# A change to a kernel

A Trainium2 kernel in raw Bass. Each change is traced through the code before it is run; then its result is given, and at the end why.

## The inputs

From the reference program:

~~~python
kernel_name = 'mk_decoder_preln_d1_seqx_r8_e9bd60'
~~~

The reference program's inputs, by name, type and shape:

~~~text
x: float32 [16, 56, 512]
ctx_4096: float32 [16, 1500, 512]
L0_attn_wq: float32 [512, 512]
L0_attn_wk: float32 [512, 128]
L0_attn_wv: float32 [512, 128]
L0_attn_wo: float32 [512, 512]
L0_xattn_Wq_d: float32 [512, 64]
L0_xattn_W_qk: float32 [64, 512]
L0_xattn_Wkv_d: float32 [512, 32]
L0_xattn_Wv_u: float32 [32, 512]
L0_ffn_gate: float32 [8, 16]
L0_ffn_kernel: float32 [512, 512]
L0_ffn_bias: float32 [512]
L0_ffn_lora_A: float32 [16, 32, 512]
L0_ffn_lora_B: float32 [16, 512, 32]
L0_ffn_lora_A_shared: float32 [32, 512]
L0_ffn_lora_B_shared: float32 [512, 32]
~~~

## The kernel

This version passes the check below. Parts that the changes do not touch are left out, as marked.

~~~python
from contextlib import ExitStack
import concourse.bass as bass
from concourse import mybir
F32 = mybir.dt.float32
F32R = mybir.dt.float32r
ALU = mybir.AluOpType
ACT = mybir.ActivationFunctionType
AX = mybir.AxisListType
B, S, D = 16, 56, 512
PAIRS = B // 2
SLOT = 64
CH = D // 128
G, R, HD = 8, 4, 16
H, L = 16, 32
LQ = D // 8
NK = 1500
KT = NK // 4
KC = 125
KG = KT // KC
HN = H * S
HALF = HN // 2
ROWT = HN // 128
KP = NK // 3
PIECES = ROWT * 3
RANK, NL = 32, 16
EPS = 1e-5
NEG = -1e30
PR = 8
STB = 3
GROUPS = 2 * KG
ADDS = 4 * KG - 1
LOOP_BODIES = 2
FIRST_LOOPED, LAST_LOOPED = 1, 6
IDENT_MADE, MASKS_MADE, PADS_MADE, ALL_MADE = 2, 6, 12, 14
PIECES_IN = [3, 3, 3, 3, 0, 0, 0, 3, 3, 3, 3, 0]
STEPS = [
    [("L0", "n"), ("A", "a"), ("N0", "n"), ("M", 2), ("T1", "n")],
    [("CT", "a"), ("M", 1), ("K", "n"), ("M", 2)],
    [("Q1", "n"), ("M", 3)],
    [("S0", "n"), ("M", 1), ("S1", "n"), ("S2", "n"), ("S3", "n")],
    [("MT", "m"), ("SE0", "n"), ("A", "b"), ("SE1", "n"), ("SN0", "n")],
    [("CT", "b"), ("SN1", "n")],
    [("V", "n"), ("P0", "n"), ("P1", "n"), ("P2", "n"), ("P3", "n"), ("XC", "f"), ("M", 2)],
    [("O1", "n"), ("Y", "f"), ("M", 2)],
    [("W1", "n"), ("M", 1), ("DN", "f"), ("N1", "n"), ("YT", "f"), ("M", 1), ("N2", "f")],
    [("T2", "n"), ("CQ", "n"), ("M", 2)],
    [("T3", "f"), ("H0", "n"), ("M", 1), ("H1", "n"), ("F1", "f")],
    [("MT", "o"), ("F2", "f"), ("H2", "n"), ("H3", "n")],
]
BANK = {"A": (0, 1), "T1": 0, "CT": (0, 1), "K": 0, "Q1": 1, "S0": 0, "S1": 1, "S2": 0, "S3": 1, "MT": 1,
        "V": 1, "P0": 0, "P1": 1, "P2": 0, "P3": 1, "O1": 0, "Y": 1, "W1": 0, "DN": 1, "YT": 0,
        "T2": 1, "CQ": 0, "T3": 1, "H0": 0, "H1": 1, "F1": 0, "F2": 0, "H2": 1, "H3": 0}
def steps_of(i, g):
    done = sum(PIECES_IN[g // GROUPS * GROUPS:g + 1])
    done += sum(w for h in range(g // GROUPS * GROUPS, g) for name, w in STEPS[h] if name == "M")
    for name, w in STEPS[g]:
        if name == "M":
            if 2 * i + g // GROUPS < B:
                yield name, range(done, done + w)
            done += w
            continue
        n = {"n": i + 1, "f": i - 1, "a": 2 * i + 1, "b": 2 * i + 2, "m": 2 * i, "o": 2 * i + 1}[w]
        if 0 <= n < (PAIRS if w in "nf" else B):
            yield name, n
def pieces_within(g):
    done = sum(PIECES_IN[g // GROUPS * GROUPS:g])
    done += sum(w for h in range(g // GROUPS * GROUPS, g) for name, w in STEPS[h] if name == "M")
    return range(done, done + PIECES_IN[g])
def decoder_layer(nc, x, ctx_t, wq, wk, wv, wo, wq_d, w_qk, wkv_d, wv_u, gate_t, kern, bias,
                  lora_a, lora_b, lora_as, lora_bs, out):
    with ExitStack() as stack:
        rates = {}
        def sb(name, shape, dt=F32):
            return stack.enter_context(nc.sbuf_tensor(name, shape, dt))
        def bank(name):
            return stack.enter_context(nc.psum_tensor(name, [128, 512], F32))
        def sem(name, per_pair):
            s = stack.enter_context(nc.semaphore(name))
            rates[s.name] = per_pair * LOOP_BODIES
            return s
# ... lines 81 to 96 left out
        acc = sb("acc", [KC, 2, H, 128])
# ... lines 98 to 107 left out
        khat = sb("khat", [128, 2, G, S])
        vhat = sb("vhat", [128, 2, G // 2, 2 * HD])
        cqt = sb("cqt", [96, 128])
        ct_f = sb("ct_f", [128, KT])
        ct_hl = sb("ct_hl", [128, 2, KT], F32R)
        mx_p = sb("mx_p", [128, PIECES])
        nm = sb("nm", [128, ROWT])
        nm_hl = sb("nm_hl", [128, 2, ROWT], F32R)
        m_t = sb("m_t", [2 * ROWT, 128])
        r_den = sb("r_den", [128, H])
        y_t = sb("y_t", [128, H // 4, 128])
        ax_t = sb("ax_t", [96, 128])
        sm = sb("sm", [128, 3, R * G])
        stats = sb("stats", [128, 3, 7])
        mv = sb("mv", [128, 3, 2])
        rstd = sb("rstd", [128, 3, 2])
        ident = sb("ident", [128, 128])
        ones = sb("ones", [128, 1])
        gmask = sb("gmask", [128, G])
        e8 = sb("e8", [128, 8])
        cmask = sb("cmask", [128, S])
        minus_half = sb("minus_half", [128, 1])
        eps_col = sb("eps_col", [128, 1])
        g8 = sb("g8", [128, PAIRS])
        gkron = sb("gkron", [128, PAIRS, 8])
        spare = ctx_sb[:, 1, :, :].rearrange("p c k -> p (c k)")
        lora_raw = [spare[:, 0:2048], spare[:, 2048:4096]]
        lora_eff = [p_ring[0:64, :, :].rearrange("p a b -> p (a b)"),
                    acc[0:64, :, :, :].rearrange("p a h s -> p (a h s)")]
        st_ps = [bank(f"st_ps{n}") for n in range(STB)]
        mx_ps = [bank(f"mx_ps{n}") for n in range(2)]
        pv_ps = bank("pv_ps")
        mi_ps = [bank(f"mi_ps{n}") for n in range(2)]
        a_eff = nc.dram_tensor("a_eff", [PAIRS, D, RANK], F32).ap()
        b_eff = nc.dram_tensor("b_eff", [PAIRS, RANK, D], F32).ap()
# ... lines 143 to 161 left out
        ln = [sem("ln0", 3), sem("ln1", 4), sem("ln2", 5)]
# ... lines 163 to 187 left out
        cq_sb = sem("cq_sb", 1)
        qh_hi = sem("qh_hi", 4)
        qh_lo = sem("qh_lo", 4)
        a_f = sem("a_f", 2)
        a_hi = sem("a_hi", 2)
        a_lo = sem("a_lo", 2)
        ct_sb = sem("ct_sb", 2)
        mt_sb = sem("mt_sb", 2)
        yu_sb = sem("yu_sb", 1)
        r_sb = sem("r_sb", 1)
        t3_sb = sem("t3_sb", 1)
        f1_sb = sem("f1_sb", 1)
        f2_sb = sem("f2_sb", 1)
        def step_bank(name, n):
            b = BANK[name]
            return mi_ps[b[n % 2] if isinstance(b, tuple) else b]
        def lora_bank(q):
            return [*st_ps, *mx_ps, pv_ps][q % 6]
        block = stack.enter_context(nc.Block())
        def counter(at):
            def due(s, count):
                assert count > 0
                return count if at[0] is None else at[0] * rates[s.name] + count
            return due
        def run_bodies(eng, at, body):
            body(0)
            with eng.Fori(0, (LAST_LOOPED - FIRST_LOOPED + 1) // LOOP_BODIES) as rnd:
                at[0] = rnd
                for i in range(FIRST_LOOPED, FIRST_LOOPED + LOOP_BODIES):
                    body(i)
                at[0] = None
            for i in range(LAST_LOOPED + 1, PAIRS + 1):
                body(i)
        @block.sync
        def _(sp):
# ... lines 223 to 225 left out
            def pair_index(n):
                return n if at[0] is None else at[0] * LOOP_BODIES + n
            def batch_index(b):
                return b if at[0] is None else at[0] * (2 * LOOP_BODIES) + b
            def load_x(n):
                if n >= 2:
                    sp.wait_ge(ln[1], due(ln[1], 4 * (n - 2) + 1))
                for h in range(2):
                    dma(x_sb[h * SLOT:h * SLOT + S, n % 2, :], x[pair_index(n), h]).then_inc(x_in[n % 2], 16)
            def load_ctx(b):
                if b >= 2:
                    sp.wait_ge(ps["A"], due(ps["A"], b - 1))
                dma(ctx_sb[:, b % 2, :, :],
                    ctx_t[batch_index(b)].rearrange("(p c) k -> p c k", c=CH)).then_inc(ctx_in[b % 2], 16)
            def load_ab(n):
                dma(a_sb[:, :, 0:RANK],
                    a_eff[pair_index(n)].rearrange("(c p) r -> p c r", p=128)).then_inc(ab_in, 16)
                dma(b_sb[0:RANK, :], b_eff[pair_index(n)]).then_inc(ab_in, 16)
            def spread_ct(b):
                for part, dst in ((0, 0), (1, L), (0, 2 * L)):
                    if dst == 0:
                        sp.wait_ge(a_hi, due(a_hi, b + 1))
                    if dst == L:
                        sp.wait_ge(a_lo, due(a_lo, b + 1))
                    for t in range(4):
                        dma(c_st[dst:dst + L, b % 4, t * KT:(t + 1) * KT].bitcast(F32),
                            ct_hl[t * L:(t + 1) * L, part, :].bitcast(F32)).then_inc(cst_in[b % 4], 16)
            def spread_m(b):
                sp.wait_ge(mt_sb, due(mt_sb, b + 1))
                for part in range(2):
                    dma(q_st[96 + part:97 + part, b // 2 % 2, b % 2, :].bitcast(F32)
                        .rearrange("a (j p) -> a j p", p=128),
                        m_t[part * ROWT:(part + 1) * ROWT, :]).then_inc(m_in[b % 2], 16)
            def store_y(n):
                sp.wait_ge(f2_sb, due(f2_sb, n + 1))
                for h in range(2):
                    dma(out[pair_index(n), h], x3n[h * SLOT:h * SLOT + S, :]).then_inc(y_out, 16)
# ... lines 263 to 305 left out
            run_bodies(sp, at, body)
            sp.wait_ge(y_out, due(y_out, 32 * PAIRS + 16))
        @block.tensor
        def _(pe):
# ... lines 310 to 312 left out
            def four_transposes(bank_, src):
                for c in range(4):
                    last = pe.transpose(bank_[:, c * 128:(c + 1) * 128], src[:, c * 128:(c + 1) * 128], ident[:, :])
                return last
            def step(name, n, i=0, g=0):
                if name == "M":
                    for p in n:
                        maxima(2 * i + g // GROUPS, p)
                if name not in BANK:
                    return
                o = step_bank(name, n)
                slot = n % 2
                if name == "T1":
                    if n:
                        pe.wait_ge(qh_lo, due(qh_lo, 4 * n))
                    pe.wait_ge(ln[0], due(ln[0], 3 * n + 3))
                    last = four_transposes(o, xn)
                elif name == "K":
                    pe.wait_ge(t1_sb, due(t1_sb, n + 1))
                    for c in range(CH):
                        last = mm(o[:, 0:128], wk_sb[:, c, :], xnt[:, c, :], start=(c == 0), stop=(c == CH - 1))
                elif name == "V":
                    if n:
                        pe.wait_ge(mt_sb, due(mt_sb, 2 * n - 1))
                    for c in range(CH):
                        last = mm(o[:, 0:128], xnt[:, c, :], wv_sb[:, c, :], start=(c == 0), stop=(c == CH - 1))
                elif name == "Q1":
                    if n:
# ... lines 341 to 355 left out
                elif name in ("P0", "P1", "P2", "P3"):
# ... lines 357 to 363 left out
                    if r >= 2:
                        pe.wait_ge(pt_sb, due(pt_sb, 4 * n + r - 1))
                    last = four_transposes(o, p1[:, r * G:(r + 1) * G, :].rearrange("p g k -> p (g k)"))
                elif name == "O1":
                    pe.wait_ge(pt_sb, due(pt_sb, 4 * n + 4))
                    for b in range(2):
                        for g in range(G // 2):
                            last = mm(o[g * 32:(g + 1) * 32, b * 256:(b + 1) * 256], vhat[:, b, g, :],
                                      p1t[:, g, :, b * SLOT:(b + 1) * SLOT], start=True, stop=True)
                elif name == "W1":
                    pe.wait_ge(o1_sb, due(o1_sb, n + 1))
                    for r in range(R):
                        last = mm(o[:, :], qt[:, r, :], wo_sb[:, r, :], start=(r == 0), stop=(r == R - 1))
                elif name == "T2":
                    if n >= 2:
                        pe.wait_ge(r_sb, due(r_sb, n - 1))
                    pe.wait_ge(ln[1], due(ln[1], 4 * n + 4))
                    last = four_transposes(o, xn)
                elif name == "CQ":
                    if n >= 2:
                        pe.wait_ge(ln[2], due(ln[2], 5 * n - 9))
                    pe.wait_ge(t2_sb, due(t2_sb, n + 1))
                    for c in range(CH):
                        last = mm(o[0:LQ, 0:128], wqd_sb[:, c, :], xnt[:, c, :], start=(c == 0), stop=(c == CH - 1))
                elif name in ("H0", "H1", "H2", "H3"):
                    k = int(name[1])
                    if k == 0:
                        pe.wait_ge(cq_sb, due(cq_sb, n + 1))
                    if k == 1 and n >= 2:
                        pe.wait_ge(t3_sb, due(t3_sb, n - 1))
                    if k == 2 and n:
                        pe.wait_ge(mt_sb, due(mt_sb, 2 * n))
                    if k == 2 and n == 0:
                        pe.wait_ge(qh_lo, due(qh_lo, 2))
                    if k == 3 and n < 2:
                        pe.wait_ge(qh_lo, due(qh_lo, 4 * n + 1))
                    if k == 3 and n >= 2:
                        pe.wait_ge(f2_sb, due(f2_sb, n - 1))
                    for h in range(4):
                        head = 4 * k + h
                        last = mm(o[0:96, h * 2 * S:(h + 1) * 2 * S], wqk_sb[:, head, :, :].rearrange("p k l -> p (k l)"),
                                  cqt[:, :].rearrange("p (b s) -> p b s", b=2)[:, :, 0:S], start=True, stop=True)
                elif name == "A":
                    if n % 2:
                        pe.wait_ge(qh_lo, due(qh_lo, 2 * n + 1))
                    elif n:
                        pe.wait_ge(s1_sb, due(s1_sb, 2 * n + 3))
                    pe.wait_ge(ctx_in[slot], due(ctx_in[slot], 16 * (n // 2 + 1)))
                    for c in range(CH):
                        for t in range(4):
                            last = mm(o[t * L:(t + 1) * L, 0:KT], wkv_sb[:, c, :],
                                      ctx_sb[:, slot, c, t * KT:(t + 1) * KT], start=(c == 0), stop=(c == CH - 1))
                elif name == "CT":
                    pe.wait_ge(a_f, due(a_f, n + 1))
                    for k in range(KG):
                        last = pe.transpose(o[0:KC, k * 128:(k + 1) * 128], ct_f[:, k * KC:(k + 1) * KC], ident[:, :])
                elif name == "MT":
                    if n % 2 == 0 and n + 2 < B:
                        pe.wait_ge(s1_sb, due(s1_sb, 2 * n + 8))
                    if n == B - 2:
                        pe.wait_ge(ct_sb, due(ct_sb, B))
                    if n % 2 and n + 1 < B:
                        pe.wait_ge(qh_lo, due(qh_lo, 2 * n + 4))
                    pe.wait_ge(nm_step, due(nm_step, 3 * n + 3))
                    last = pe.transpose(o[0:2 * ROWT, 0:128],
                                        nm_hl[:, :, :].rearrange("p a j -> p (a j)").bitcast(F32), ident[:, :])
                elif name == "Y":
                    if n >= PAIRS - 2:
                        pe.wait_ge(mt_sb, due(mt_sb, B - PAIRS + 1 + n))
                    pe.wait_ge(ox_sb, due(ox_sb, 4 * n + 4))
                    for h in range(H):
                        t, q = h % 4, h // 4
                        last = mm(o[t * 32:(t + 1) * 32, q * 2 * S:(q + 1) * 2 * S], wvu_sb[:, h * L:(h + 1) * L],
                                  ox[:, h, :, :].rearrange("p b s -> p (b s)"), start=True, stop=True)
                elif name == "DN":
                    pe.wait_ge(yu_sb, due(yu_sb, n + 1))
                    pe.wait_ge(acc_done, due(acc_done, 4 * ADDS * (n + 1)))
                    for h in range(H):
                        last = mm(o[:, h:h + 1], acc[:, slot, h, :], ones[0:KC, :], start=True, stop=True)
                elif name == "YT":
                    if n + 2 < PAIRS:
                        pe.wait_ge(ln[1], due(ln[1], 4 * n + 9))
                    elif n + 2 == PAIRS:
                        pe.wait_ge(qh_lo, due(qh_lo, 4 * PAIRS))
                    else:
                        pe.wait_ge(f2_sb, due(f2_sb, n))
                    pe.wait_ge(yu_sb, due(yu_sb, n + 1))
                    last = four_transposes(o, y_t[:, :, :].rearrange("p q s -> p (q s)"))
                elif name == "T3":
                    pe.wait_ge(ln[2], due(ln[2], 5 * n + 5))
                    last = four_transposes(o, x3n)
                elif name == "F1":
                    if n + 2 < PAIRS:
                        pe.wait_ge(qh_lo, due(qh_lo, 4 * n + 9))
                    pe.wait_ge(t3_sb, due(t3_sb, n + 1))
                    pe.wait_ge(ab_in, due(ab_in, 32 * (n + 1)))
                    for c in range(CH):
                        last = mm(o[0:2 * RANK, 0:128], a_sb[:, c, :], xnt[:, c, :],
                                  start=(c == 0), stop=(c == CH - 1))
                elif name == "F2":
                    pe.wait_ge(f1_sb, due(f1_sb, n + 1))
                    for c in range(CH):
                        mm(o[:, :], xnt[:, c, :], kern_sb[:, c, :], start=(c == 0), stop=False)
                    last = mm(o[:, :], ax_t[:, :], b_sb[:, :], start=False, stop=True)
                last.then_inc(ps[name], 1)
            def scores(b, g, t):
                unit = b * 24 + g * 4 + t
                half, k = g // KG, g % KG
                if g == 0 and t == 0:
                    pe.wait_ge(m_in[b % 2], due(m_in[b % 2], 32 * (b // 2 + 1)))
                if unit >= STB:
                    pe.wait_ge(exp_done, due(exp_done, unit - STB + 1))
                mm(st_ps[unit % STB][0:KC, 0:HALF], c_st[:, b % 4, t * KT + k * KC:t * KT + (k + 1) * KC],
                   q_st[:, b // 2 % 2, b % 2, half * HALF:(half + 1) * HALF],
                   start=True, stop=True).then_inc(st_done, 1)
            def sums(b, g):
                half, k = g // KG, g % KG
                pe.wait_ge(exp_done, due(exp_done, b * 24 + g * 4 + 4))
                if g == 0:
                    pe.wait_ge(ct_sb, due(ct_sb, b + 1))
                if k == 0 and b * 2 + half:
                    pe.wait_ge(ox_sb, due(ox_sb, b * 2 + half))
                for t in range(4):
                    unit = b * 24 + g * 4 + t
                    last = mm(pv_ps[t * L:(t + 1) * L, 0:HALF], c_nat[:, b % 4, k, t * L:(t + 1) * L],
                              p_ring[:, unit % PR, :], start=(k == 0), stop=(k == KG - 1))
                last.then_inc(pv_done, 1)
            def maxima(b, p):
                j, k = p // 3, p % 3
                if p == 0:
                    pe.wait_ge(cst_in[b % 4], due(cst_in[b % 4], 16 * 12 * (b // 4 + 1)))
                if k == 0:
                    pe.wait_ge(qh_lo, due(qh_lo, 4 * (b // 2) + ((j + 1) * 128 - 1) // (4 * S) + 1))
                if b * PIECES + p >= 2:
                    pe.wait_ge(red_done, due(red_done, b * PIECES + p - 1))
                mm(mx_ps[(b * PIECES + p) % 2][:, 0:KP], q_st[0:96, b // 2 % 2, b % 2, j * 128:(j + 1) * 128],
                   c_st[0:96, b % 4, k * KP:(k + 1) * KP], start=True, stop=True).then_inc(mx_done, 1)
            def lora_factors():
                pe.wait_ge(raw_in, due(raw_in, 16 * 3))
                pe.wait_ge(dve_c, due(dve_c, 4))
                for q in range(8):
                    if q >= 6:
                        pe.wait_ge(lora_sb, due(lora_sb, q - 5))
                    mm(lora_bank(q)[0:64, :], gkron[:, :, :].rearrange("p i e -> p (i e)"),
                       lora_raw[q // 4][:, q % 4 * 512:(q % 4 + 1) * 512], start=True, stop=True)\
                        .then_inc(lora_ps, 1)
# ... lines 510 to 523 left out
            step("V", 0)
            step("CT", 0)
            lora_factors()
            for name in ("P0", "P1", "P2", "P3", "O1", "W1", "T2", "CQ", "H0", "H1", "H2", "H3"):
                step(name, 0)
            pe.wait_ge(w_ffn, due(w_ffn, 16 * 3))
            pe.wait_ge(y_out, due(y_out, 16))
            pe.wait_ge(lora_sb, due(lora_sb, 8))
            pe.wait_ge(pool_c, due(pool_c, ALL_MADE))
            def body(i):
                for g in range(2 * GROUPS):
                    part, gg = g // GROUPS, g % GROUPS
                    bs, bm = 2 * i - 1 + part, 2 * i + part
                    todo = pieces_within(g) if bm < B else []
                    for t in range(4):
                        if 0 <= bs < B:
                            scores(bs, gg, t)
                        for p in todo[t:t + 1]:
                            maxima(bm, p)
                    bl, gl = (bs, gg - 1) if gg else (bs - 1, GROUPS - 1)
                    if 0 <= bl < B:
                        sums(bl, gl)
                    for name, n in steps_of(i, g):
                        step(name, n, i, g)
            run_bodies(pe, at, body)
        @block.scalar
        def _(act):
            at = [None]
            due = counter(at)
            def copy(dst, src, scale=1.0):
                return act.activation(dst, src, ACT.Copy, scale=scale)
            def step(name, n, i=0, g=0):
                if name == "XC":
                    act.wait_ge(ln[1], due(ln[1], 4 * n + 4))
                    if n + 2 >= PAIRS:
                        act.wait_ge(f2_sb, due(f2_sb, n))
                    copy(x3[:, :], x2_sb[:, n % 2, :]).then_inc(x3_base, 1)
                    return
                if name not in ("T1", "V", "Q1", "P0", "P1", "P2", "P3", "SE0", "SE1", "O1", "T2", "CQ", "H0", "H1", "H2",
                                "H3", "A", "CT", "MT", "Y", "T3", "F1"):
                    return
                if name in ("SE0", "SE1"):
                    k = int(name[2])
                    rows = p1[:, k * 2 * G:(k + 1) * 2 * G, 0:S]
                    act.wait_ge(soft, due(soft, 4 * n + 2 * k + 2))
                    act.activation(rows, rows, ACT.Exp).then_inc(soft_e, 1)
                    return
                o = step_bank(name, n)
                act.wait_ge(ps[name], due(ps[name], n + 1))
                if name == "T1":
                    copy(xnt[:, :, :].rearrange("p c s -> p (c s)"), o[:, :]).then_inc(t1_sb, 1)
                elif name == "V":
                    for b in range(2):
# ... lines 577 to 583 left out
                elif name[0] == "P":
                    copy(p1t[:, :, int(name[1]), :], o[:, :].rearrange("p (g s) -> p g s", g=4)).then_inc(pt_sb, 1)
                elif name == "O1":
                    copy(qt[:, :, :].rearrange("p r (b s) -> p b r s", b=2),
                         o[:, :].rearrange("p (b r s) -> p b r s", b=2, r=R)).then_inc(o1_sb, 1)
                elif name == "T2":
                    copy(xnt[:, :, :].rearrange("p c s -> p (c s)"), o[:, :]).then_inc(t2_sb, 1)
                elif name == "CQ":
                    copy(cqt[0:LQ, :], o[0:LQ, 0:128]).then_inc(cq_sb, 1)
                elif name[0] == "H":
                    k = int(name[1])
                    if n >= 2:
                        act.wait_ge(st_done, due(st_done, 24 * (2 * n - 2)))
                    for b in range(2):
                        last = copy(q_st[0:96, n % 2, b, k * 4 * S:(k + 1) * 4 * S].rearrange("p (h s) -> p h s", h=4),
                                    o[0:96, 0:448].rearrange("p (h b s) -> p b h s", b=2, s=S)[:, b])
                    last.then_inc(qh_hi, 1)
                elif name == "A":
                    if n:
                        act.wait_ge(a_lo, due(a_lo, n))
                    copy(ct_f[:, :], o[:, 0:KT]).then_inc(a_f, 1)
                elif name == "CT":
                    copy(c_nat[:, n % 4, :, :].rearrange("p k l -> p (k l)"), o[0:KC, 0:KG * 128])\
                        .then_inc(ct_sb, 1)
                elif name == "MT":
                    if n:
                        act.wait_ge(m_in[(n - 1) % 2], due(m_in[(n - 1) % 2], 32 * ((n - 1) // 2 + 1)))
                    copy(m_t[:, :], o[0:2 * ROWT, 0:128]).then_inc(mt_sb, 1)
                elif name == "Y":
                    copy(y_t[:, :, :].rearrange("p q (b s) -> p q b s", b=2)[:, :, :, 0:S],
                         o[:, 0:448].rearrange("p (q b s) -> p q b s", q=4, b=2)).then_inc(yu_sb, 1)
                elif name == "T3":
                    copy(xnt[:, :, :].rearrange("p c s -> p (c s)"), o[:, :]).then_inc(t3_sb, 1)
                elif name == "F1":
                    copy(ax_t[0:2 * RANK, :], o[0:2 * RANK, 0:128]).then_inc(f1_sb, 1)
            def exponentials(b, g):
                half = g // KG
                for t in range(4):
                    unit = b * 24 + g * 4 + t
                    act.wait_ge(st_done, due(st_done, unit + 1))
                    old = unit - PR
                    if old >= 0:
                        act.wait_ge(pv_done, due(pv_done, old // 4 + 1))
                        act.wait_ge(acc_done, due(acc_done, old // 12 * ADDS + max(old % 12, 1)))
                    act.activation(p_ring[:, unit % PR, :], st_ps[unit % STB][0:KC, 0:HALF], ACT.Exp,
                                   scale=float(L) ** -0.5).then_inc(exp_done, 1)
            def out_of_sums(b, half):
                act.wait_ge(pv_done, due(pv_done, b * 6 + half * KG + KG))
                if b % 2 == 0 and half == 0 and b:
                    act.wait_ge(ps["Y"], due(ps["Y"], b // 2))
                copy(ox[:, half * 8:half * 8 + 8, b % 2, :],
                     pv_ps[:, 0:HALF].rearrange("p (h s) -> p h s", h=8)).then_inc(ox_sb, 1)
# ... lines 636 to 638 left out
            for q in range(8):
                act.wait_ge(lora_ps, due(lora_ps, q + 1))
                copy(lora_eff[q // 4][:, q % 4 * 512:(q % 4 + 1) * 512], lora_bank(q)[0:64, :]).then_inc(lora_sb, 1)
            act.wait_ge(lora_sb, due(lora_sb, 8))
            for k, dst in enumerate((a_eff, b_eff)):
# ... lines 644 to 648 left out
            def body(i):
                for g in range(2 * GROUPS):
                    part, gg = g // GROUPS, g % GROUPS
                    bs = 2 * i - 1 + part
                    if 0 <= bs < B:
                        exponentials(bs, gg)
                    bl, gl = (bs, gg - 1) if gg else (bs - 1, GROUPS - 1)
                    if 0 <= bl < B and gl % KG == KG - 1:
                        out_of_sums(bl, gl // KG)
                    for name, n in steps_of(i, g):
                        step(name, n, i, g)
            run_bodies(act, at, body)
        @block.vector
        def _(ve):
            at = [None]
            due = counter(at)
            def statistics(which, n, src):
                s = ln[which]
                k = (3 * n, 4 * n + 1, 5 * n + 2)[which]
                ve.bn_stats(stats[:, which, 0:6], src).then_inc(s, 1)
                ve.wait_ge(s, due(s, k + 1))
                ve.tensor_copy(stats[:, which, 6:7], eps_col[:, :])
                ve.bn_aggr(mv[:, which, :], stats[:, which, 0:6]).then_inc(s, 1)
            def normalise(which, n, src, dst):
                ve.wait_ge(ln_pow[which], due(ln_pow[which], n + 1))
                ve.tensor_scalar(dst, src, mv[:, which, 0:1], rstd[:, which, 1:2], ALU.subtract, ALU.mult)\
                    .then_inc(ln[which], 1)
            def step(name, n, i=0, g=0):
                if name == "M":
# ... lines 678 to 681 left out
                if name == "L0":
                    ve.wait_ge(x_in[slot], due(x_in[slot], 32 * (n // 2 + 1)))
                    statistics(0, n, x_sb[:, slot, :])
                elif name == "N0":
                    normalise(0, n, x_sb[:, slot, :], xn[:, :])
                elif name == "N1":
                    normalise(1, n, x2_sb[:, slot, :], xn[:, :])
                elif name == "N2":
                    normalise(2, n, x3[:, :], x3n[:, :])
                elif name in ("SN0", "SN1"):
                    softmax_end(n, int(name[2]))
                if name not in BANK:
                    return
                o = step_bank(name, n)
                if name in ("K", "S0", "S1", "S2", "S3", "W1", "H0", "H1", "H2", "H3", "DN", "YT", "F2"):
                    ve.wait_ge(ps[name], due(ps[name], n + 1))
                if name == "K":
                    for b in range(2):
                        k = o[:, b * SLOT:b * SLOT + S].unsqueeze(1).to_broadcast([128, G, S])
                        ve.tensor_tensor(khat[:, b, :, :], k, gmask[:, :].unsqueeze(2).to_broadcast([128, G, S]),
                                         ALU.mult).then_inc(k_sb, 1)
                elif name in ("S0", "S1", "S2", "S3"):
                    r = int(name[1])
                    ve.tensor_tensor(p1[:, r * G:(r + 1) * G, 0:S], o[:, 0:G * S].rearrange("p (g k) -> p g k", g=G),
# ... lines 706 to 709 left out
                elif name == "W1":
                    if n >= 2:
                        ve.wait_ge(x3_base, due(x3_base, n - 1))
                    ve.tensor_tensor(x2_sb[:, slot, :], o[:, :], x_sb[:, slot, :], ALU.add).then_inc(ln[1], 1)
                    ve.wait_ge(ln[1], due(ln[1], 4 * n + 1))
                    statistics(1, n, x2_sb[:, slot, :])
                elif name[0] == "H":
                    k = int(name[1])
                    ve.wait_ge(qh_hi, due(qh_hi, 4 * n + k + 1))
                    for b in range(2):
                        q = q_st[64:96, slot, b, k * 4 * S:(k + 1) * 4 * S].rearrange("p (h s) -> p h s", h=4)
                        last = ve.tensor_tensor(q, o[64:96, 0:448].rearrange("p (h b s) -> p b h s", b=2, s=S)[:, b],
                                                q.bitcast(F32), ALU.subtract)
                    last.then_inc(qh_lo, 1)
                elif name == "A":
                    if n:
                        ve.wait_ge(cst_in[(n - 1) % 4], due(cst_in[(n - 1) % 4], 16 * 12 * ((n - 1) // 4 + 1)))
                    ve.wait_ge(a_f, due(a_f, n + 1))
                    ve.tensor_copy(ct_hl[:, 0, :], ct_f[:, :]).then_inc(a_hi, 1)
                    ve.wait_ge(a_hi, due(a_hi, n + 1))
                    ve.tensor_tensor(ct_hl[:, 1, :], ct_f[:, :], ct_hl[:, 0, :].bitcast(F32), ALU.subtract)\
                        .then_inc(a_lo, 1)
                elif name == "DN":
                    ve.reciprocal(r_den[:, :], o[:, 0:H]).then_inc(r_sb, 1)
                elif name == "YT":
                    ve.wait_ge(y_out, due(y_out, 32 * n + 16))
                    ve.wait_ge(r_sb, due(r_sb, n + 1))
                    ve.tensor_tensor(x3n[:, :].rearrange("p (h d) -> p h d", d=L), o[:, :].rearrange("p (h d) -> p h d", d=L),
                                     r_den[:, :].unsqueeze(2).to_broadcast([128, H, L]), ALU.mult).then_inc(ln[2], 1)
                    ve.wait_ge(ln[2], due(ln[2], 5 * n + 1))
                    ve.wait_ge(x3_base, due(x3_base, n + 1))
                    ve.tensor_tensor(x3[:, :], x3n[:, :], x3[:, :], ALU.add).then_inc(ln[2], 1)
                    ve.wait_ge(ln[2], due(ln[2], 5 * n + 2))
                    statistics(2, n, x3[:, :])
                elif name == "F2":
                    ve.tensor_tensor(x3n[:, :], o[:, :], x3[:, :], ALU.add).then_inc(f2_sb, 1)
            def softmax(n, k):
                rows = p1[:, k * 2 * G:(k + 1) * 2 * G, 0:S]
                most = sm[:, 0, k * 2 * G:(k + 1) * 2 * G]
                ve.wait_ge(s1_sb, due(s1_sb, 4 * n + 2 * k + 2))
                ve.tensor_reduce(most, rows, AX.X, ALU.max).then_inc(soft, 1)
                ve.wait_ge(soft, due(soft, 4 * n + 2 * k + 1))
                ve.tensor_tensor(rows, rows, most.unsqueeze(2).to_broadcast([128, 2 * G, S]), ALU.subtract)\
                    .then_inc(soft, 1)
            def softmax_end(n, k):
                rows = p1[:, k * 2 * G:(k + 1) * 2 * G, 0:S]
                total, inverse = (sm[:, j, k * 2 * G:(k + 1) * 2 * G] for j in (1, 2))
                ve.wait_ge(soft_e, due(soft_e, 2 * n + k + 1))
                ve.tensor_reduce(total, rows, AX.X, ALU.add).then_inc(soft_n, 1)
                ve.wait_ge(soft_n, due(soft_n, 6 * n + 3 * k + 1))
                ve.reciprocal(inverse, total).then_inc(soft_n, 1)
                ve.wait_ge(soft_n, due(soft_n, 6 * n + 3 * k + 2))
                ve.tensor_tensor(rows, rows, inverse.unsqueeze(2).to_broadcast([128, 2 * G, S]), ALU.mult)\
                    .then_inc(soft_n, 1)
            def reduce_piece(b, p):
                unit = b * PIECES + p
                ve.wait_ge(mx_done, due(mx_done, unit + 1))
                ve.tensor_reduce(mx_p[:, p:p + 1], mx_ps[unit % 2][:, 0:KP], AX.X, ALU.max).then_inc(red_done, 1)
                if p == PIECES - 1:
                    negated_maxima(b)
            def negated_maxima(b):
                ve.wait_ge(red_done, due(red_done, (b + 1) * PIECES))
                ve.tensor_reduce(nm[:, :], mx_p[:, :].rearrange("p (j k) -> p j k", k=3), AX.X, ALU.max, negate=True)\
                    .then_inc(nm_step, 1)
                ve.wait_ge(nm_step, due(nm_step, 3 * b + 1))
                if b:
                    ve.wait_ge(ps["MT"], due(ps["MT"], b))
                ve.tensor_copy(nm_hl[:, 0, :], nm[:, :]).then_inc(nm_step, 1)
                ve.wait_ge(nm_step, due(nm_step, 3 * b + 2))
                ve.tensor_tensor(nm_hl[:, 1, :], nm[:, :], nm_hl[:, 0, :].bitcast(F32), ALU.subtract)\
                    .then_inc(nm_step, 1)
# ... lines 781 to 797 left out
            ve.tensor_tensor(gkron[:, :, :], g8[:, :].unsqueeze(2).to_broadcast([128, PAIRS, 8]),
                             e8[:, :].unsqueeze(1).to_broadcast([128, PAIRS, 8]), ALU.mult).then_inc(dve_c, 1)
            step("SN0", 0)
            step("SN1", 0)
            for name in ("W1", "N1", "H0", "H1", "H2", "H3"):
                step(name, 0)
            def body(i):
                for g in range(2 * GROUPS):
                    part, gg = g // GROUPS, g % GROUPS
                    bm = 2 * i + part
                    if bm < B:
                        for p in pieces_within(g):
                            reduce_piece(bm, p)
                    for name, n in steps_of(i, g):
                        step(name, n, i, g)
            run_bodies(ve, at, body)
        @block.gpsimd
        def _(po):
            at = [None]
            due = counter(at)
            def add_up(b, half):
                if 0 <= b < B:
                    base = (b * 2 + half) * ADDS
                    dst = acc[:, b // 2 % 2, half * 8:(half + 1) * 8, b % 2 * SLOT:b % 2 * SLOT + S]
                for k in range(1, ADDS + 1):
                    if 0 <= b < B:
                        unit = (b * 2 + half) * 12 + k
                        po.wait_ge(exp_done, due(exp_done, unit + 1))
                        if k == 1:
                            first = p_ring[:, (unit - 1) % PR, :].rearrange("p (h s) -> p h s", s=S)
                        else:
                            po.wait_ge(acc_done, due(acc_done, base + k - 1))
                            first = dst
                        po.tensor_tensor(dst, first, p_ring[:, unit % PR, :].rearrange("p (h s) -> p h s", s=S), ALU.add).then_inc(acc_done, 1)
            def power(which, n):
                if not 0 <= n < PAIRS:
                    return
                po.wait_ge(ln[which], due(ln[which], (3 * n + 2, 4 * n + 3, 5 * n + 4)[which]))
                po.tensor_tensor(rstd[:, which, 0:1], mv[:, which, 1:2], eps_col[:, :], ALU.add)\
                    .then_inc(ln_eps[which], 1)
                po.wait_ge(ln_eps[which], due(ln_eps[which], n + 1))
                po.tensor_tensor(rstd[:, which, 1:2], rstd[:, which, 0:1], minus_half[:, :], ALU.pow)\
                    .then_inc(ln_pow[which], 1)
            made = [0]
            def make(instruction):
                made[0] += 1
                instruction.then_inc(pool_c, 1)
                po.wait_ge(pool_c, due(pool_c, made[0]))
# ... lines 846 to 866 left out
            po.wait_ge(eff_out, due(eff_out, 32))
            make(po.memset(acc[:, :, :, :], 1.0))
            assert made[0] == ALL_MADE
            power(1, 0)
            def body(i):
                power(0, i + 1)
                for half in range(2):
                    add_up(2 * i - 1, half)
                add_up(2 * i, 0)
                power(1, i + 1)
                power(2, i - 1)
                add_up(2 * i, 1)
            run_bodies(po, at, body)
def kernel(**inputs):
    import numpy as np
    import concourse.bacc as bacc
    from concourse.bass_utils import run_bass_kernel_spmd
    a = {k: np.asarray(v) for k, v in inputs.items()}
    arrays = {
        "x": a["x"].reshape(PAIRS, 2, S, D),
        "ctx_t": a["ctx_4096"].transpose(0, 2, 1),
        "wq": a["L0_attn_wq"].reshape(D, G, R, HD).transpose(0, 2, 1, 3).reshape(D, D),
        "wk": a["L0_attn_wk"],
        "wv": a["L0_attn_wv"],
        "wo": a["L0_attn_wo"].reshape(G, R, HD, D).transpose(1, 0, 2, 3).reshape(D, D),
        "wq_d": a["L0_xattn_Wq_d"],
        "w_qk": a["L0_xattn_W_qk"],
        "wkv_d": a["L0_xattn_Wkv_d"],
        "wv_u": a["L0_xattn_Wv_u"],
        "gate_t": np.repeat(a["L0_ffn_gate"].transpose(1, 0), 8, axis=0),
        "kern": a["L0_ffn_kernel"],
        "bias": a["L0_ffn_bias"].reshape(1, D),
        "lora_a": a["L0_ffn_lora_A"].transpose(0, 2, 1),
        "lora_b": a["L0_ffn_lora_B"].transpose(0, 2, 1),
        "lora_as": a["L0_ffn_lora_A_shared"].transpose(1, 0),
        "lora_bs": a["L0_ffn_lora_B_shared"].transpose(1, 0),
    }
    nc = bacc.Bacc("TRN2", target_bir_lowering=False, num_devices=1, dynamic_dma_scratch_size=1024)
    ins, feed = {}, {}
    for name, value in arrays.items():
        value = np.ascontiguousarray(value)
        feed[f"in_{name}"] = value
        ins[name] = nc.dram_tensor(f"in_{name}", value.shape, mybir.dt.from_np(value.dtype), kind="ExternalInput").ap()
    out = nc.dram_tensor("out_y", (PAIRS, 2, S, D), F32, kind="ExternalOutput").ap()
    decoder_layer(nc, **ins, out=out)
    result = run_bass_kernel_spmd(nc, [feed], core_ids=[0])
    return result.results[0]["out_y"].reshape(B, S, D)
~~~

## The check

Each version is built for the chip and then run in the instruction-level simulator with its race detector on. The run must end, and the outputs must be finite and agree with the reference within bounds. A version can fail by a data race, a semaphore race, a deadlock, NaN or inf, wrong values, a read of memory that it has not written, or a refusal by the build. The simulator fills memory that was never written with NaN and refuses most reads of bytes that still belong to an earlier tile.

## Change 1, to the kernel above

~~~diff
--- before.py
+++ after.py
@@ -32,24 +32,24 @@
 LOOP_BODIES = 2
 FIRST_LOOPED, LAST_LOOPED = 1, 6
 IDENT_MADE, MASKS_MADE, PADS_MADE, ALL_MADE = 2, 6, 12, 14
-PIECES_IN = [3, 3, 3, 3, 0, 0, 0, 3, 3, 3, 3, 0]
+PIECES_IN = [3, 3, 3, 3, 0, 0, 0, 3, 3, 0, 3, 0]
 STEPS = [
-    [("L0", "n"), ("A", "a"), ("N0", "n"), ("M", 2), ("T1", "n")],
-    [("CT", "a"), ("M", 1), ("K", "n"), ("M", 2)],
+    [("L0", "n"), ("N0", "n"), ("A", "a"), ("M", 2), ("T1", "n"), ("M", 1)],
+    [("CT", "a"), ("K", "n"), ("M", 2)],
     [("Q1", "n"), ("M", 3)],
     [("S0", "n"), ("M", 1), ("S1", "n"), ("S2", "n"), ("S3", "n")],
     [("MT", "m"), ("SE0", "n"), ("A", "b"), ("SE1", "n"), ("SN0", "n")],
     [("CT", "b"), ("SN1", "n")],
-    [("V", "n"), ("P0", "n"), ("P1", "n"), ("P2", "n"), ("P3", "n"), ("XC", "f"), ("M", 2)],
-    [("O1", "n"), ("Y", "f"), ("M", 2)],
-    [("W1", "n"), ("M", 1), ("DN", "f"), ("N1", "n"), ("YT", "f"), ("M", 1), ("N2", "f")],
-    [("T2", "n"), ("CQ", "n"), ("M", 2)],
-    [("T3", "f"), ("H0", "n"), ("M", 1), ("H1", "n"), ("F1", "f")],
-    [("MT", "o"), ("F2", "f"), ("H2", "n"), ("H3", "n")],
+    [("V", "n"), ("P0", "n"), ("P1", "n"), ("M", 1), ("P2", "n"), ("P3", "n"), ("XC", "f"), ("M", 2)],
+    [("O1", "n"), ("M", 1), ("Y", "f"), ("M", 2)],
+    [("DN", "f"), ("M", 1), ("W1", "n"), ("M", 1), ("DT", "f"), ("N1", "n")],
+    [("T2", "n"), ("YT", "f"), ("CQ", "n"), ("M", 2)],
+    [("N2", "f"), ("H0", "n"), ("M", 1), ("T3", "f"), ("H1", "n"), ("M", 1), ("F1", "f")],
+    [("MT", "o"), ("H2", "n"), ("H3", "n"), ("F2", "f")],
 ]
 BANK = {"A": (0, 1), "T1": 0, "CT": (0, 1), "K": 0, "Q1": 1, "S0": 0, "S1": 1, "S2": 0, "S3": 1, "MT": 1,
-        "V": 1, "P0": 0, "P1": 1, "P2": 0, "P3": 1, "O1": 0, "Y": 1, "W1": 0, "DN": 1, "YT": 0,
-        "T2": 1, "CQ": 0, "T3": 1, "H0": 0, "H1": 1, "F1": 0, "F2": 0, "H2": 1, "H3": 0}
+        "V": 1, "P0": 0, "P1": 1, "P2": 0, "P3": 1, "O1": 0, "Y": 1, "W1": 0, "DN": 1, "DT": 1, "YT": 1,
+        "T2": 0, "CQ": 0, "T3": 0, "H0": 1, "H1": 1, "F1": 0, "F2": 0, "H2": 0, "H3": 1}
 def steps_of(i, g):
     done = sum(PIECES_IN[g // GROUPS * GROUPS:g + 1])
     done += sum(w for h in range(g // GROUPS * GROUPS, g) for name, w in STEPS[h] if name == "M")
@@ -114,6 +114,7 @@
         nm = sb("nm", [128, ROWT])
         nm_hl = sb("nm_hl", [128, 2, ROWT], F32R)
         m_t = sb("m_t", [2 * ROWT, 128])
+        den = sb("den", [128, 512])
         r_den = sb("r_den", [128, H])
         y_t = sb("y_t", [128, H // 4, 128])
         ax_t = sb("ax_t", [96, 128])
@@ -122,7 +123,7 @@
         mv = sb("mv", [128, 3, 2])
         rstd = sb("rstd", [128, 3, 2])
         ident = sb("ident", [128, 128])
-        ones = sb("ones", [128, 1])
+        ones = sb("ones", [128, L])
         gmask = sb("gmask", [128, G])
         e8 = sb("e8", [128, 8])
         cmask = sb("cmask", [128, S])
@@ -194,6 +195,7 @@
         ct_sb = sem("ct_sb", 2)
         mt_sb = sem("mt_sb", 2)
         yu_sb = sem("yu_sb", 1)
+        dn_sb = sem("dn_sb", 1)
         r_sb = sem("r_sb", 1)
         t3_sb = sem("t3_sb", 1)
         f1_sb = sem("f1_sb", 1)
@@ -323,8 +325,6 @@
                 o = step_bank(name, n)
                 slot = n % 2
                 if name == "T1":
-                    if n:
-                        pe.wait_ge(qh_lo, due(qh_lo, 4 * n))
                     pe.wait_ge(ln[0], due(ln[0], 3 * n + 3))
                     last = four_transposes(o, xn)
                 elif name == "K":
@@ -375,13 +375,9 @@
                     for r in range(R):
                         last = mm(o[:, :], qt[:, r, :], wo_sb[:, r, :], start=(r == 0), stop=(r == R - 1))
                 elif name == "T2":
-                    if n >= 2:
-                        pe.wait_ge(r_sb, due(r_sb, n - 1))
                     pe.wait_ge(ln[1], due(ln[1], 4 * n + 4))
                     last = four_transposes(o, xn)
                 elif name == "CQ":
-                    if n >= 2:
-                        pe.wait_ge(ln[2], due(ln[2], 5 * n - 9))
                     pe.wait_ge(t2_sb, due(t2_sb, n + 1))
                     for c in range(CH):
                         last = mm(o[0:LQ, 0:128], wqd_sb[:, c, :], xnt[:, c, :], start=(c == 0), stop=(c == CH - 1))
@@ -389,23 +385,23 @@
                     k = int(name[1])
                     if k == 0:
                         pe.wait_ge(cq_sb, due(cq_sb, n + 1))
-                    if k == 1 and n >= 2:
-                        pe.wait_ge(t3_sb, due(t3_sb, n - 1))
-                    if k == 2 and n:
+                    if k == 0 and n >= 2:
+                        pe.wait_ge(ln[2], due(ln[2], 5 * n - 9))
+                    if k == 1:
+                        pe.wait_ge(qh_lo, due(qh_lo, 4 * n + 1))
+                    if k == 2 and n >= 2:
+                        pe.wait_ge(f1_sb, due(f1_sb, n - 1))
+                    if k == 3 and n:
                         pe.wait_ge(mt_sb, due(mt_sb, 2 * n))
-                    if k == 2 and n == 0:
+                    if k == 3 and n == 0:
                         pe.wait_ge(qh_lo, due(qh_lo, 2))
-                    if k == 3 and n < 2:
-                        pe.wait_ge(qh_lo, due(qh_lo, 4 * n + 1))
-                    if k == 3 and n >= 2:
-                        pe.wait_ge(f2_sb, due(f2_sb, n - 1))
                     for h in range(4):
                         head = 4 * k + h
                         last = mm(o[0:96, h * 2 * S:(h + 1) * 2 * S], wqk_sb[:, head, :, :].rearrange("p k l -> p (k l)"),
                                   cqt[:, :].rearrange("p (b s) -> p b s", b=2)[:, :, 0:S], start=True, stop=True)
                 elif name == "A":
                     if n % 2:
-                        pe.wait_ge(qh_lo, due(qh_lo, 2 * n + 1))
+                        pe.wait_ge(qh_lo, due(qh_lo, 2 * n + 2))
                     elif n:
                         pe.wait_ge(s1_sb, due(s1_sb, 2 * n + 3))
                     pe.wait_ge(ctx_in[slot], due(ctx_in[slot], 16 * (n // 2 + 1)))
@@ -438,29 +434,31 @@
                 elif name == "DN":
                     pe.wait_ge(yu_sb, due(yu_sb, n + 1))
                     pe.wait_ge(acc_done, due(acc_done, 4 * ADDS * (n + 1)))
-                    for h in range(H):
-                        last = mm(o[:, h:h + 1], acc[:, slot, h, :], ones[0:KC, :], start=True, stop=True)
+                    for t in range(4):
+                        last = mm(o[t * L:(t + 1) * L, :], ones[0:KC, :], acc[:, slot, t:H:4, :], start=True, stop=True)
+                elif name == "DT":
+                    pe.wait_ge(dn_sb, due(dn_sb, n + 1))
+                    for q in range(H // 4):
+                        last = mm(o[:, q * 4:(q + 1) * 4], den[:, q * 128:(q + 1) * 128], ident[:, 0:128:L],
+                                  start=True, stop=True)
                 elif name == "YT":
-                    if n + 2 < PAIRS:
-                        pe.wait_ge(ln[1], due(ln[1], 4 * n + 9))
-                    elif n + 2 == PAIRS:
-                        pe.wait_ge(qh_lo, due(qh_lo, 4 * PAIRS))
-                    else:
-                        pe.wait_ge(f2_sb, due(f2_sb, n))
+                    pe.wait_ge(r_sb, due(r_sb, n + 1))
                     pe.wait_ge(yu_sb, due(yu_sb, n + 1))
                     last = four_transposes(o, y_t[:, :, :].rearrange("p q s -> p (q s)"))
                 elif name == "T3":
+                    if n + 2 >= PAIRS:
+                        pe.wait_ge(f2_sb, due(f2_sb, n))
                     pe.wait_ge(ln[2], due(ln[2], 5 * n + 5))
                     last = four_transposes(o, x3n)
                 elif name == "F1":
-                    if n + 2 < PAIRS:
-                        pe.wait_ge(qh_lo, due(qh_lo, 4 * n + 9))
                     pe.wait_ge(t3_sb, due(t3_sb, n + 1))
                     pe.wait_ge(ab_in, due(ab_in, 32 * (n + 1)))
                     for c in range(CH):
                         last = mm(o[0:2 * RANK, 0:128], a_sb[:, c, :], xnt[:, c, :],
                                   start=(c == 0), stop=(c == CH - 1))
                 elif name == "F2":
+                    if n + 2 < PAIRS:
+                        pe.wait_ge(qh_lo, due(qh_lo, 4 * n + 11))
                     pe.wait_ge(f1_sb, due(f1_sb, n + 1))
                     for c in range(CH):
                         mm(o[:, :], xnt[:, c, :], kern_sb[:, c, :], start=(c == 0), stop=False)
@@ -535,14 +533,14 @@
                     part, gg = g // GROUPS, g % GROUPS
                     bs, bm = 2 * i - 1 + part, 2 * i + part
                     todo = pieces_within(g) if bm < B else []
+                    bl, gl = (bs, gg - 1) if gg else (bs - 1, GROUPS - 1)
                     for t in range(4):
                         if 0 <= bs < B:
                             scores(bs, gg, t)
                         for p in todo[t:t + 1]:
                             maxima(bm, p)
-                    bl, gl = (bs, gg - 1) if gg else (bs - 1, GROUPS - 1)
-                    if 0 <= bl < B:
-                        sums(bl, gl)
+                        if t == 1 and 0 <= bl < B:
+                            sums(bl, gl)
                     for name, n in steps_of(i, g):
                         step(name, n, i, g)
             run_bodies(pe, at, body)
@@ -560,7 +558,7 @@
                     copy(x3[:, :], x2_sb[:, n % 2, :]).then_inc(x3_base, 1)
                     return
                 if name not in ("T1", "V", "Q1", "P0", "P1", "P2", "P3", "SE0", "SE1", "O1", "T2", "CQ", "H0", "H1", "H2",
-                                "H3", "A", "CT", "MT", "Y", "T3", "F1"):
+                                "H3", "A", "CT", "MT", "Y", "DN", "T3", "F1"):
                     return
                 if name in ("SE0", "SE1"):
                     k = int(name[2])
@@ -612,6 +610,8 @@
                 elif name == "Y":
                     copy(y_t[:, :, :].rearrange("p q (b s) -> p q b s", b=2)[:, :, :, 0:S],
                          o[:, 0:448].rearrange("p (q b s) -> p q b s", q=4, b=2)).then_inc(yu_sb, 1)
+                elif name == "DN":
+                    copy(den[:, :], o[:, :]).then_inc(dn_sb, 1)
                 elif name == "T3":
                     copy(xnt[:, :, :].rearrange("p c s -> p (c s)"), o[:, :]).then_inc(t3_sb, 1)
                 elif name == "F1":
@@ -693,7 +693,7 @@
                 if name not in BANK:
                     return
                 o = step_bank(name, n)
-                if name in ("K", "S0", "S1", "S2", "S3", "W1", "H0", "H1", "H2", "H3", "DN", "YT", "F2"):
+                if name in ("K", "S0", "S1", "S2", "S3", "W1", "H0", "H1", "H2", "H3", "DT", "YT", "F2"):
                     ve.wait_ge(ps[name], due(ps[name], n + 1))
                 if name == "K":
                     for b in range(2):
@@ -729,7 +729,7 @@
                     ve.wait_ge(a_hi, due(a_hi, n + 1))
                     ve.tensor_tensor(ct_hl[:, 1, :], ct_f[:, :], ct_hl[:, 0, :].bitcast(F32), ALU.subtract)\
                         .then_inc(a_lo, 1)
-                elif name == "DN":
+                elif name == "DT":
                     ve.reciprocal(r_den[:, :], o[:, 0:H]).then_inc(r_sb, 1)
                 elif name == "YT":
                     ve.wait_ge(y_out, due(y_out, 32 * n + 16))
@@ -815,11 +815,11 @@
         def _(po):
             at = [None]
             due = counter(at)
-            def add_up(b, half):
+            def add_up(b, half, since=1, until=ADDS):
                 if 0 <= b < B:
                     base = (b * 2 + half) * ADDS
                     dst = acc[:, b // 2 % 2, half * 8:(half + 1) * 8, b % 2 * SLOT:b % 2 * SLOT + S]
-                for k in range(1, ADDS + 1):
+                for k in range(since, until + 1):
                     if 0 <= b < B:
                         unit = (b * 2 + half) * 12 + k
                         po.wait_ge(exp_done, due(exp_done, unit + 1))
@@ -874,8 +874,9 @@
                     add_up(2 * i - 1, half)
                 add_up(2 * i, 0)
                 power(1, i + 1)
+                add_up(2 * i, 1, until=3)
                 power(2, i - 1)
-                add_up(2 * i, 1)
+                add_up(2 * i, 1, since=4)
             run_bodies(po, at, body)
 def kernel(**inputs):
     import numpy as np
~~~

### Trace

1. The hunks, in order.
   - PIECES_IN, STEPS and BANK: maxima pieces are redistributed. N0 moves before A, DN before W1, YT to group 9, N2 to group 10 and F2 to the end of group 11. New step DT in bank 1. YT moves to bank 1, T2, T3 and H2 to bank 0, H0 and H3 to bank 1.
   - SBUF: `den` [128, 512]; `ones` grows to [128, L]. New semaphore `dn_sb`.
   - PE waits: T1, T2, CQ, F1 and YT lose waits; H0 to H3, A, T3 and F2 get different ones.
   - DN becomes four 32-row matmuls; DT picks columns with `ident[:, 0:128:L]`.
   - `sums` moves to t == 1 inside the scores loop.
   - ACT copies DN to `den`; DVE takes the reciprocal from DT.
   - Pool: `add_up(2i, 1)` is split around `power(2, i - 1)`.

2. Piece counts. PIECES = 7 * 3 = 21. Part 0: PIECES_IN 12, M 3+2+3+1 = 9, total 21, last piece in group 3; MT(2i) is in group 4. Part 1: PIECES_IN 3+3+3 = 9, M 3+3+2+2+2 = 12, total 21. The last is the second M of group 10, and MT(2i+1) follows in group 11. `steps_of` and `pieces_within` use the same tables, so DVE and PE agree on every number.

3. Bank 0 in body i, PE order: T1, K, S0, S2, A(2i+2), CT, P0, P2, O1, W1, T2, CQ, T3, F1, H2, F2.
   - T2 after W1: waits ln[1] 4n+4, above W1's 4n+1.
   - CQ after T2: `t2_sb`.
   - T3 after CQ of pair i+1: H0 earlier on PE waited `cq_sb`.
   - F1 after T3: `t3_sb`.
   - H2 after F1 of pair n-2: `f1_sb` n-1.
   - F2 after H2 of pair n+2: `qh_lo` 4n+11 = 4(n+2)+3.

4. Does T1 lose its guard? Its predecessor in bank 0 is now F2 of body i-1, read by DVE as `ve.tensor_tensor(x3n[:, :], o[:, :], x3[:, :], ALU.add)`. T1 waits ln[0] 3n+3, raised by N0 in body i, later on DVE than F2. The Trainium skill's PSUM page calls the VectorE queue strict FIFO. The H step already rests on DVE completion order: of its two `tensor_tensor` only `last.then_inc(qh_lo, 1)` signals, and PE overwrites the bank after it. At i = 0 the predecessor is the prologue's H2, read by DVE before N0 of pair 1. Ordered.

5. Bank 1: A(2i+1), CT, Q1, S1, S3, MT(2i), V, P1, P3, Y, DN, DT, YT, H0, H1, MT(2i+1), H3.
   - A after H3 of pair i: `qh_lo` 2(2i+1)+2 = 4i+4, all four quarters.
   - DN after Y: `yu_sb`. DT after DN: `dn_sb`. YT after DT: `r_sb` n+1.
   - H0 of pair n after YT of n-2: ln[2] 5n-9 = 5(n-2)+1, YT's first increment.
   - H1 after H0: `qh_lo` 4n+1. MT(2i+1) after H1: 2(2i+1)+4 = 4(i+1)+2.
   - H3 after MT(2n-1): `mt_sb` 2n.
   - Y after P3: O1, earlier on PE, waited `pt_sb` 4n+4 of the same pair as P3.

6. Edges. Prologue pair 0: H0 follows P3, covered by O1's wait; H2 follows CQ, covered by `cq_sb`; H3 follows H1, `qh_lo` 2. Pair 1 (i = 0) has no Y or YT, and H0 again follows P3.
   Body 7: pair 8 is absent. Y(6) waits `mt_sb` 15. T3(6) follows F2(5), wait `f2_sb` 6. MT(15) has no explicit bank wait there; its predecessor is YT(6), and T3(6) has waited ln[2] 35 on PE first. F2(6) follows F1(6) by `f1_sb`.
   Body 8: Y(7) waits `mt_sb` 16, T3(7) waits `f2_sb` 7. These close.

7. Loop counts. Bodies 1 and 2 are traced with a register offset. New counts: H0 at n = 2 gives 1, `f1_sb` n-1 gives 1, F2 at n = 0 gives 11, `dn_sb` is 1 per pair, rate 2. All are positive. Conditions such as `n + 2 < PAIRS` hold for each of bodies 1 to 6 (n = 0..5).

8. Is the new denominator right? DN: `o[t * L:(t + 1) * L, :]` from `ones[0:KC, :]` [125, 32] and `acc[:, slot, t:H:4, :]` [125, 4, 128]: 512 fp32 columns, one bank. Row 32t, column q*128+s holds head 4q+t. DT: out[s, 4q+t] = den[32t, q*128+s], hence head 4q+t in column 4q+t, as `r_den` expects. The output starts 0, 32, 64, 96 are already used by A and O1. A flat output with a 3-D moving operand is already used by H. Each matmul starts and stops alone, so cleared bits lose no partial sum. All 128 rows and 512 columns of `den` are written before DT. The slot padding in `acc` is 1.0 from the memset, so it sums to 125 and stays finite.

9. Reuse of `den`: ACT writes it after ps["DN"] n+1, and PE issued DT(n-1) before DN(n). The skill's TensorE page says matmuls start and complete in program order, so the old read is over. `r_den` is written and read only by DVE, with the `r_sb` wait before the read.

10. x3: the old H3 waited `f2_sb` n-1, which kept ACT's XC behind the earlier F2 read of x3. Is that order lost? XC in body i group 6 overwrites x3, read by F2(i-2) in body i-1. ACT has done T1 of body i first: ps["T1"] needs ln[0] from N0, after F2 on DVE. For n+2 >= PAIRS the explicit `f2_sb` wait remains. Order kept another way.

11. xn and xnt. N0 overwrites xn after DVE waited ps["H3"], later on PE than T2. The xnt copies T1, T2 and T3 each wait for a PE step issued behind the last reader (F2, V, CQ). No overlap.

12. Deadlock through Pool. `power(2, i-1)` now follows adds 1 to 3 of batch 2i, half 1, needing exponentials through offset 15, group 9. It waits for YT's statistics, DVE group 9. N2 and T3 in group 10 need it. ACT's exponentials in group 10 (offsets 16..19) need adds for offsets 8..11, all half 0. Group 11 (20..23) needs `max(old % 12, 1)` up to 3, exactly the adds placed first. Adds from k = 4 wait base+3, already due. DN needs only adds through batch 2i-1, before `add_up(2i, 0)`. No cycle there.

13. Deadlock in groups 0 and 8. N0 before A on DVE waits `power(0, i+1)`, needing L0 and the finished adds of batch 2i-2; neither needs DVE's A. PE's A needs only the context and `qh_lo`. Group 8: PE is DN, M, W1, M, DT; ACT's DN comes after its group exponentials; DVE is M, W1, M, DT, N1. Each wait points backwards.

14. `sums` at t == 1. It waits for the preceding group's exponentials, which ACT issues before that group's steps. `out_of_sums` for gl = 5 runs after this group's exponentials, whose scores at t = 2 and 3 follow the sums on PE. At body 8, group 6, bs = 16 but bl = 15, and the condition tests bl, so the last sums are issued.

15. Left-out lines: the `ps` table (needs a "DT" entry), the memset of `ones`, the SP body and the SBUF total. The first two may be written over BANK and `ones[:, :]`; nothing printed denies it. SBUF grows by 2048 + 124 bytes per partition.

16. Weighing. Every changed bank handover has a wait or an engine-order argument. The riskiest new access is T1's write over F2's bank, closed by `pe.wait_ge(ln[0], due(ln[0], 3 * n + 3))` with N0 behind F2 on DVE. What doubt remains lies in the unprinted `ps`, `ones` and space lines. The forecast is a pass.

Verdict before the run: it passes the check (chance of passing: 84 in 100).

### Result

The version passed the check.

## Why change 1 passed

A near version deadlocked:

~~~text
DeadlockException: Deadlock detected!
simulate(): machine quiescent with 7 timeline(s) still parked — deadlock:
  Core 0: DVE waits for PE, PE waits for DVE.
  The program has branches, so an instruction said to be still to come may never run.
  Core 0: DVE is stuck at I-4622 (TensorReduce, kernel.py:771): mx_done (Sem136) is 47 and must be >= 48. PE I-863 (Matmult, kernel.py:501) adds 1 on each pass of its loop, and PE is stuck in that loop at I-6374; 125 more instructions would add to it.
[cut]
~~~

From that version to this one:

~~~diff
--- before.py
+++ after.py
@@ -326,8 +326,4 @@
                 slot = n % 2
                 if name == "T1":
-                    if n >= 2:
-                        pe.wait_ge(f2_sb, due(f2_sb, n - 1))
-                    if n == 1:
-                        pe.wait_ge(qh_lo, due(qh_lo, 3))
                     pe.wait_ge(ln[0], due(ln[0], 3 * n + 3))
                     last = four_transposes(o, xn)
~~~

T1's place is the easiest to break. T1 of pair n = i+1 opens bank 0 in body i, from n = 3 on just behind F2 of body i-1, which is pair n-3. DVE reads that result before it runs N0 of pair n. So `pe.wait_ge(ln[0], due(ln[0], 3 * n + 3))`, met only by N0's increment, also covers the bank. At n = 1 the predecessor is the prologue's H2, and at n = 2 it is H2 of pair 1 in body 0, again ahead of N0 on DVE. The Trainium skill's PSUM page calls the VectorE queue strict FIFO.

The near version also waited `f2_sb` for n-1. In body i that count is i, which only F2 of pair i-1 supplies, in group 11 of the same body, behind T1 on PE. PE therefore waits for work behind itself.

The message fits body 1. For batch 2 the units start at 42. Three pieces of `PIECES_IN` and the `("M", 2)` before T1 make `mx_done` 47. The `("M", 1)` after T1 is piece 5, which DVE needs as 48. PE likely stops at T1's wait for `f2_sb` 1; the message names only I-6374.

The deciding rule comes from the code: a wait may not ask for an increment that depends on a later instruction of the same queue. The passing text has no such wait.

The trace in hindsight. The forecast was right. Step 4 decided it: F2 of body i-1 precedes N0 on DVE, so the `ln[0]` wait replaces the removed one. It passes over body 1, where no F2 has run yet and H2 of pair 1 is the predecessor; the same order covers it. Steps 3, 5 and 6 recount correctly, as do the piece totals 12 + 9 and 9 + 12 and Pool's split at 3 in step 12. Step 15 rested on left-out lines: the `ps` entry for "DT", the memset of `ones`, the SP body and the SBUF total. The simulated pass settles those as far as the check reaches. A chip run was not made.

To carry over. When bank waits are rewritten after steps are reordered, find which body raises each awaited count: a wait early in a body must not need an increment from a step later in that body on the same queue, and a removed wait needs another that implies the bank's last read.
